# A change to a kernel

A Trainium2 kernel in raw Bass. Each change is traced through the code before it is run; then its result is given, and at the end why.

## The inputs

From the reference program:

~~~python
kernel_name = 'mk_prb_d2_jaxref_r8_9ec310'
~~~

The reference program's inputs, by name, type and shape:

~~~text
L0_attn_x: float32 [2, 1024, 128]
L0_attn_wq: float32 [128, 128]
L0_attn_wk: float32 [128, 128]
L0_attn_wv: float32 [128, 128]
L0_attn_wgq: float32 [128, 64]
L0_attn_wgk: float32 [128, 64]
L0_attn_wgv: float32 [128, 64]
L0_attn_r_out_w: float32 [64, 128]
L0_attn_gate_local_w: float32 [16, 8]
L0_attn_gate_remote_w: float32 [16, 8]
L0_attn_w_out: float32 [128, 128]
L0_ffn_wg: float32 [128, 8]
L0_ffn_w1: float32 [8, 128, 512]
L0_ffn_b1: float32 [8, 512]
L0_ffn_w2: float32 [8, 512, 128]
L0_ffn_b2: float32 [8, 128]
L1_attn_Wq: float32 [128, 128]
L1_attn_bq: float32 [128]
L1_attn_Wk: float32 [128, 128]
L1_attn_bk: float32 [128]
L1_attn_Wv: float32 [128, 128]
L1_attn_bv: float32 [128]
L1_attn_Wo: float32 [128, 128]
L1_attn_bo: float32 [128]
L1_ffn_Wgate: float32 [128, 8]
L1_ffn_bgate: float32 [8]
L1_ffn_W1: float32 [8, 128, 256]
L1_ffn_b1: float32 [8, 256]
L1_ffn_W2: float32 [8, 128, 256]
L1_ffn_b2: float32 [8, 256]
L1_ffn_Wg: float32 [8, 256, 256]
L1_ffn_bg: float32 [8, 256]
L1_ffn_Wl: float32 [8, 256, 256]
L1_ffn_bl: float32 [8, 256]
L1_ffn_W3: float32 [8, 256, 128]
L1_ffn_b3: float32 [8, 128]
~~~

## The kernel

This version passes the check below. Parts that the changes do not touch are left out, as marked.

~~~python
from contextlib import ExitStack
import numpy as np
import concourse.bass as bass
from concourse import mybir
F32 = mybir.dt.float32
BF16 = mybir.dt.bfloat16
I32 = mybir.dt.int32
U32 = mybir.dt.uint32
ALU = mybir.AluOpType
ACT = mybir.ActivationFunctionType
X = mybir.AxisListType.X
P = 128
B, S = 2, 1024
N = B * S
T = N // P
E = 8
WIN = 32
NLAT = 64
CH = 256
NCH = S // CH
NB = CH // WIN
NP2 = NB // 2
UL, UG = 4, 2
U = UL + UG
HD = 8
NQ = N // 512
WARM = (4, 3, 20, 12, 8, 2, 4, 6, 4, 4, 5)
NH = P // HD
VW = HD + 1
NEG = -1e30
F0 = 512
CAP = N // E
J0 = E * CAP // P
F1 = 256
J1 = 2 * N // P + E - 1
W12, WGL, W3 = 2 * F1, 4 * F1, 2 * P
BIAS1 = 4 * F1 + P
WEIGHTS = ["wq", "wk", "wv", "wout", "rout", "Wq", "Wk", "Wv", "Wo"]
COL = {name: 128 * i for i, name in enumerate(WEIGHTS)}
at = 128 * len(WEIGHTS)
for name, width in (("wgq", 64), ("wgk", 64), ("wgv", 64), ("wg", 8), ("Wgate", 8), ("glw", 1), ("grw", 1), ("bq", 1)):
    COL[name] = at
    at += width
NW = at
CF = {}
at = 0
for name, width in (("ident", 128), ("heads", 128), ("heads_hgd", 128), ("ones_row", 128), ("mine", 4), ("head", P // 8), ("iota_e", 8), ("iota_j", J1),
                    ("trash0", J0), ("trash1", J1), ("reset", 128), ("thresholds", 16), ("thresholds_one", E), ("part", 1), ("hi", 2 * T)):
    CF[name] = at
    at += width
NCF = at
CB = {}
at = 0
for name, width in (("before", 128), ("ones", 128), ("iota", 128), ("spread", 128), ("local", 7 * 64), ("first", NCH * 64), ("latent", NCH * 512)):
    CB[name] = at
    at += width
NCB = at
def constants():
    p = np.arange(P)
    f = {"ident": np.eye(P), "heads": p[:, None] // HD == p[None] // HD}
    c = np.arange(P)
    head_of = 4 * (c // 8 % 4) + c // 32
    f["heads_hgd"] = p[:, None] // HD == head_of[None]
    f["mine"] = (p[:, None] // HD % 4 == np.arange(4)[None]) / np.sqrt(np.float32(HD))
    f["ones_row"] = np.ones((P, P))
    f["head"] = p[:, None] // HD == np.arange(P // HD)[None]
    f["iota_e"] = np.broadcast_to(np.arange(E), (P, E))
    f["iota_j"] = np.broadcast_to(np.arange(J1), (P, J1))
    f["trash0"] = N + P * np.arange(J0)[None] + p[:, None]
    f["trash1"] = 2 * N + P * np.arange(J1)[None] + p[:, None]
    f["reset"] = np.broadcast_to(np.arange(P) % T != 0, (P, P))
    f["thresholds"] = np.broadcast_to(P * np.arange(16), (P, 16))
    f["thresholds_one"] = np.ones((P, E))
    f["part"] = p[:, None]
    f["hi"] = np.broadcast_to(1 + np.arange(2 * T), (P, 2 * T))
    b = {"before": p[:, None] < p[None], "ones": np.ones((P, P)), "iota": np.broadcast_to(p, (P, P))}
    i = p[:, None] % WIN
    b["spread"] = p[:, None] == p[None] % WIN
    j = np.arange(64)[None]
    local = (j > i) & (j <= i + WIN)
    b["local"] = np.where(np.tile(local, (1, NB - 1)), 0, NEG)
    b["first"] = np.where(np.concatenate([local & (j >= WIN)] + [local] * (NCH - 1), 1), 0, NEG)
    s = 32 * (np.arange(4 * 512)[None] // 64) + i
    b["latent"] = np.where(np.arange(4 * 512)[None] % 64 <= s // (S // NLAT), 0, NEG)
    cf, cb = np.zeros((P, NCF), np.float32), np.zeros((P, NCB), mybir.dt.np(BF16))
    for src, dst, cols in ((f, cf, CF), (b, cb, CB)):
        for k, v in src.items():
            dst[:, cols[k]:cols[k] + v.shape[1]] = v
    return cf, cb
class Steps:
    def __init__(self, eng, sem):
        self.eng, self.sem, self.n, self.base = eng, sem, 0, 0
    def __call__(self, ins):
        self.mark(ins)
        self.wait()
    def mark(self, ins):
        ins.then_inc(self.sem, 1)
        self.n += 1
    def wait(self, back=0):
        self.eng.wait_ge(self.sem, self.base + (self.n - back))
def turns(eng, step, peel, trips, unroll, total):
    for i in range(peel):
        step(0, i, True)
    with eng.Fori(0, trips) as q:
        for k in range(peel, peel + unroll):
            step(q, k, False)
    for i in range(peel + trips * unroll, total):
        step(0, i, True)
def attention_turns(eng, step):
    turns(eng, step, 1, 3, 2, B * NCH)
def expert_turns(eng, step):
    turns(eng, step, 2, 2, 2, E + 1)
def tile_turns(eng, step):
    turns(eng, step, 4, 8, 4, J1 + 4)
def expert_reader(eng, te):
    loaded = {}
    def expert_of(q, k):
        key = (id(q), k)
        if key not in loaded:
            loaded[key] = (q, eng.value_load(te[0:1, bass.ds(4 * q + k, 1)], min_val=0, max_val=E - 1))
        return loaded[key][1]
    return expert_of
def program(nc, ins, out):
    ctx = ExitStack()
    def sb(name, shape, dt=F32):
        return ctx.enter_context(nc.sbuf_tensor(name, shape, dt))
    def sem(name):
        return ctx.enter_context(nc.semaphore(name))
    def dram(name, rows):
        return nc.dram_tensor(name, [rows, P], F32, kind="Internal").ap()
# ... lines 131 to 133 left out
    with ctx:
        wts, cf, cb = sb("wts", [P, NW]), sb("cf", [P, NCF]), sb("cb", [P, NCB], BF16)
        rows1 = sb("rows1", [P, 3 * P + E])
        x = sb("x", [P, T, P])
        xn = sb("xn", [P, T, P])
# ... lines 139 to 168 left out
        def part(*dims):
            n = int(np.prod(dims))
            ap = shared[:, off[0]:off[0] + n]
            off[0] += n
            return ap
        qd = part(NB, 4, WIN).rearrange("p (b h i) -> p b h i", b=NB, h=4)
        gqd = part(NB, 4, WIN).rearrange("p (b h i) -> p b h i", b=NB, h=4)
        vd_flat, gvd_flat = part(NP2, UL, 2, 4, VW), part(UG, 2, 4, VW)
        vd = vd_flat.rearrange("p (c b h o) -> p c b h o", c=NP2 * UL, b=2, h=4)
        gvd = gvd_flat.rearrange("p (g b h o) -> p g b h o", g=UG, b=2, h=4)
        prob, probT = (part(2, 512).rearrange("p (r n) -> p r n", r=2) for _ in range(2))
        oall_flat = part(U, NB, 4, VW)
        oall = oall_flat.rearrange("p (u b h o) -> p u b h o", u=U, b=NB, h=4)
        att_flat, attT_flat = part(NB, 2, 32), part(NB, 2, 32)
        rmax, rsum = sb("rmax", [P, 2, NB]), sb("rsum", [P, U, NB])
        eg, sg = sb("eg", [P, 2, CH]), sb("sg", [P, 2, CH])
        near, mix = sb("near", [P, CH]), sb("mix", [P, CH])
        we = sb("we", [P, 2, 2 * F0 + 4])
        b2e = sb("b2e", [P, 2, P])
        xg, xgT = sb("xg", [P, 4, P]), sb("xgT", [P, 2 * P])
        hT = sb("hT", [P, 4, 2 * P])
        ysb = sb("ysb", [P, 4, P])
        ig, isc = sb("ig", [P, 4], I32), sb("isc", [P, 4], I32)
        w1s = sb("w1s", [P, E, W12 + WGL + W3])
        kexp, kf = sb("kexp", [P, 4, P]), sb("kf", [P, 4, P])
        vf = sb("vf", [P, 4, P + 1])
        kvx, ksum = sb("kvx", [P, B, P + NH]), sb("ksum", [P, B])
        qe, qf0, qf1, at1, aT = (sb(n, [P, 512]) for n in ("qe", "qf0", "qf1", "at1", "aT"))
        den, rden = sb("den", [P, 2, 2 * NH]), sb("rden", [P, 2, 2 * NH])
        xtT = sb("xtT", [P, 2, P])
        z, zT, oT = (kexp[:].rearrange("p t d -> p (t d)")[:, 0:F1], kexp[:].rearrange("p t d -> p (t d)")[:, F1:],
                     kf[:].rearrange("p t d -> p (t d)")[:, 0:F1])
        zeros, h12, hgl, sil, og = qe, aT, qf0, at1[:, 0:F1], qf1[:].rearrange("p (r f) -> p r f", r=2)
        bank = [ctx.enter_context(nc.psum_tensor(f"bank{i}", [P, 512], F32)) for i in range(8)]
        q_bank, num_bank, qf = (bank[6], bank[5]), (bank[7], bank[0]), (qf0, qf1)
        hidden_bank = (1, 2, 4, 5)
        def w(name, width=P):
            return wts[:, COL[name]:COL[name] + width]
        def c(name, width):
            return cf[:, CF[name]:CF[name] + width]
        def cbf(name, width, start=0):
            return cb[:, CB[name] + start:CB[name] + start + width]
        ident = c("ident", P)
        s_x = [sem(f"x_in{i}") for i in range(4)]
        s_cf, s_cb, s_wts, s_rows1 = sem("f32_constants_in"), sem("bf16_constants_in"), sem("weights_in"), sem("rows1_in")
        s_w1, s_bias1, s_rstd, s_xn2 = sem("w1_in"), sem("bias1_in"), sem("rstd_ready"), sem("xn_ready_by_act")
        dve_own, pool_own = sem("dve_own"), sem("pool_own")
        s_zero, s_y0z, s_xn, s_xt, s_xTs, s_xnd = (sem(n) for n in (
            "buffers_filled", "y0_zeroed", "xn_ready", "x_turned", "xnT_ready", "xn_in_dram"))
        s_lg, s_gin, s_gexp, s_cnt, s_pos, s_posread, s_islo, s_inv, s_route = (sem(n) for n in (
            "logits", "gate_in", "gate_exp", "choices_ready", "positions", "positions_read", "is_lo_ready", "inverse",
            "routed"))
        s_gatew, s_xw, s_sum, s_p1, s_gkv, s_p3, s_p4 = (sem(n) for n in (
            "gate_w_ready", "xw_ready", "sums_ready", "qk_made", "latents_made", "v_made", "gates_made"))
        s_qd, s_gqd, s_kend, s_kT, s_gk, s_vd, s_eg, s_sg = (sem(n) for n in (
            "qd_ready", "gqd_ready", "k_end_kept", "kT_ready", "latents_ready", "vd_ready", "eg_ready", "sg_ready"))
        s_S, s_max, s_sub, s_exp, s_tr, s_pte, s_pv, s_oe = (sem(n) for n in (
            "scores", "maxima", "shifted", "probs", "probs_turned", "probT_ready", "weighted", "weighted_out"))
        s_lgread, s_g1, s_p_att, s_rsum, s_att, s_rem, s_m0read, s_mix, s_proj, s_x1 = (sem(n) for n in (
            "logits_read", "gates_plus_one", "attT_ready", "rsum_ready", "att_ready", "remote_made", "remote_read", "mixed", "projected", "x_added"))
        s_we = [sem(f"we_in{i}") for i in range(2)]
        s_xg = [sem(f"rows_in{i}") for i in range(4)]
        s_ys = [sem(f"rows_out{i}") for i in range(4)]
        s_ig, s_isc, s_index_seen = sem("gather_index"), sem("scatter_index"), sem("index_seen")
        s_tx, s_xgT, s_h, s_gelu, s_y, s_ysb = (sem(n) for n in (
            "rows_turned", "rowsT_ready", "hidden", "gelu_done", "y_made", "y_ready"))
        s_y0 = [sem(f"y0_back{i}") for i in range(4)]
        s_stats, s_quarter, s_last_quarter = (sem(n) for n in ("statistics_ready", "quarter_added", "last_quarter_added"))
        s_hit, s_ids = sem("slot_tile_hit"), sem("high_parts_ready")
        s_bo, s_kv, s_kexp, s_vf, s_kmin, s_kf, s_kvsum, s_kvx = (sem(n) for n in (
            "bo_added", "kv_made", "kexp_ready", "vf_ready", "kexp_clipped", "kf_ready", "kv_summed", "kvx_ready"))
        s_qp, s_qe, s_qf, s_num, s_at, s_aTt, s_aT, s_o1, s_x2 = (sem(n) for n in (
            "q1_made", "qe_ready", "qf_ready", "num_made", "at_ready", "at_turned", "aT_ready", "att1_made", "x2_added"))
        t_x, t_xTs, t_h, t_hb, t_z, t_zT, t_zTs, t_g, t_gb, t_sil, t_o, t_oT, t_oTs, t_y, t_ysb = (
            sem("t_" + n) for n in ("x", "xTs", "h", "hb", "z", "zT", "zTs", "g", "gb", "sil", "o", "oT", "oTs", "y", "ysb"))
        s_yk = [sem(f"y1_back{i}") for i in range(4)]
        s_second, s_res, s_out = sem("second_shares"), sem("result"), sem("out_done")
        block = ctx.enter_context(nc.Block())
        def ids_of(layer):
            n, width = ((T, J0), (2 * T, J1))[layer]
            return ids[:].rearrange("p n a j -> p (n a j)")[:, 0:n * 2 * width].rearrange("p (n a j) -> p n a j", n=n, a=2)
        def x_tile_T(t):
            b, o = divmod(t * P, S)
            return xnT[:, b, WIN + o:WIN + o + P]
        @block.sync
        def _(sp):
            xv = ins["x"].rearrange("(t p) d -> p t d", p=P)
            for i in range(4):
                sp.dma_start(x[:, 4 * i:4 * i + 4, :], xv[:, 4 * i:4 * i + 4, :]).then_inc(s_x[i], 16)
            sp.dma_start(cf[:], ins["cf"]).then_inc(s_cf, 16)
            sp.dma_start(cb[:], ins["cb"]).then_inc(s_cb, 16)
            sp.dma_start(wts[:], ins["wts"]).then_inc(s_wts, 16)
            sp.dma_start(rows1[:], ins["rows1"].partition_broadcast(P)).then_inc(s_rows1, 16)
            xd = xn0_rows.rearrange("(t p) d -> p t d", p=P)
            for i in range(4):
# ... lines 264 to 271 left out
            def biases(e):
                sp.dma_start(bias1[:, e, :], ins["bias1"][:, e, :].partition_broadcast(P)).then_inc(s_bias1, 16)
# ... lines 274 to 300 left out
            ov = out.rearrange("(t p) d -> p t d", p=P)
            for i, done in ((0, 1), (2, 2), (1, None), (3, 3)):
                if done:
                    sp.wait_ge(s_res, done)
                else:
                    sp.wait_ge(s_last_quarter, 3)
                sp.dma_start(ov[:, 4 * i:4 * i + 4, :], x[:, 4 * i:4 * i + 4, :]).then_inc(s_out, 16)
            sp.wait_ge(s_out, 64)
        @block.gpsimd
        def _(pool):
# ... lines 311 to 316 left out
            pool.memset(vf[:, :, P:P + 1], 1.0).then_inc(s_zero, 1)
            pool.memset(kT[:, :, 0:WIN], 0.0).then_inc(s_zero, 1)
            pool.wait_ge(s_zero, 8)
            for blk in range(2):
                rows = slice(64 * blk, 64 * blk + 64)
                pool.memset(vd[rows, :, blk, :, HD], 1.0).then_inc(s_zero, 1)
                pool.memset(gvd[rows, :, blk, :, HD], 1.0).then_inc(s_zero, 1)
            zrows = y0_rows[0:N, :].rearrange("(p r) d -> p (r d)", p=P)
            for i in range(4):
                pool.dma_start(zrows[:, 512 * i:512 * i + 512], zeros[:]).then_inc(s_y0z, 16)
            pool.wait_ge(s_zero, 12)
            pool.wait_ge(s_xTs, 4)
            def windows(q, k, single):
                n = 2 * q + k
                b, start = k % B, (q + k // 2) * CH
                if not single or k:
                    pool.wait_ge(s_p3, n)
                for half in range(2):
                    src = xnT[:, b, WIN * half:].rearrange("p s -> p s")[:, bass.ds(start, CH)]
                    pool.tensor_copy(xw[:, :, WIN * half:WIN * half + WIN], src.rearrange("p (b i) -> p b i", i=WIN)).then_inc(s_xw, 1)
            attention_turns(pool, windows)
            def gather(src, frm, j, k):
                slot_b = k[1] % 4
                pool.tensor_copy(ig[:, slot_b:slot_b + 1], frm[:, bass.ds(j, 1)]).then_inc(s_ig, 1)
                pool.wait_ge(s_ig, k[0] + 1)
                pool.sem_inc(s_index_seen, 1)
                pool.indirect_dma_start(
                    out=xg[:, slot_b, :], out_offset=None, in_=src,
                    in_offset=bass.IndirectOffsetOnAxis(ap=ig[:, slot_b:slot_b + 1].bitcast(U32), axis=0)
                ).then_inc(s_xg[slot_b], 16)
            def scatter(dst, to, j, k):
                slot_b = k[1] % 4
                pool.tensor_copy(isc[:, slot_b:slot_b + 1], to[:, bass.ds(j, 1)]).then_inc(s_isc, 1)
                pool.wait_ge(s_isc, k[0] + 1)
                pool.sem_inc(s_index_seen, 1)
                pool.indirect_dma_start(
                    out=dst, in_=ysb[:, slot_b, :], in_offset=None,
                    out_offset=bass.IndirectOffsetOnAxis(ap=isc[:, slot_b:slot_b + 1].bitcast(U32), axis=0)
                ).then_inc(s_ys[slot_b], 16)
            pool.wait_ge(s_route, 1)
            pool.wait_ge(s_xnd, 64)
            pool.wait_ge(s_y0z, 64)
            for j in range(4):
                gather(xn0_rows, from0, j, (j, j))
            def expert(q, k, single):
                e = 2 * q + k
                if not single or k + 2 < E:
                    pool.wait_ge(s_tx, e + 1)
                    for s in range(2):
                        j = 4 * q + (2 * (k + 2) + s)
                        gather(xn0_rows, from0, j, (j, 2 * (k + 2) + s))
                if not single or k >= 1:
                    for s in range(2):
                        j = 4 * q + (2 * (k - 1) + s)
                        pool.wait_ge(s_ysb, j + 1)
                        scatter(y0_rows, to0, j, (j, 2 * (k - 1) + s))
            expert_turns(pool, expert)
            pool.wait_ge(s_y0[1], 16)
            tiles_ = slice(4, 8)
            pool.tensor_tensor(xn[:, tiles_, :], xn[:, tiles_, :], gate[:, tiles_].unsqueeze(2).broadcast_to([P, 4, P]), ALU.mult).then_inc(s_quarter, 1)
            pool.wait_ge(s_quarter, 1)
            pool.tensor_tensor(x[:, tiles_, :], x[:, tiles_, :], xn[:, tiles_, :], ALU.add).then_inc(s_quarter, 1)
            pool.wait_ge(s_rows1, 16)
            pool.wait_ge(s_xn, 8)
            pool.wait_ge(s_xn2, 8)
            pool.tensor_tensor(x[:], x[:], rows1[:, 2 * P:3 * P].unsqueeze(1).broadcast_to([P, T, P]), ALU.add).then_inc(s_bo, 1)
            pool.wait_ge(s_hit, 1)
            shape = [P, 2 * T, J1]
            pool.tensor_tensor(ids_of(1)[:, :, 0, :], is_hi[:], c("hi", 2 * T).unsqueeze(2).broadcast_to(shape), ALU.mult).then_inc(s_ids, 1)
            pool.wait_ge(s_route, 2)
            pool.wait_ge(s_xnd, 128)
            for j in range(3):
                gather(xn1_rows, from1, j, (J0 + j, j))
            def tile(q, k, single):
                i = 4 * q + k
                if not single or k + 3 < J1:
                    pool.wait_ge(t_x, i)
                    gather(xn1_rows, from1, i + 3, (J0 + i + 3, k + 3))
                if not single or 4 <= k:
                    pool.wait_ge(t_ysb, i - 3)
                    scatter(y1_rows, to1, i - 4, (J0 + i - 4, k - 4))
# ... lines 398 to 400 left out
            first = xnT[:, b, o:o + 512].rearrange("p (t d) -> p t d", d=P)
            pool.tensor_tensor(first, first, w1c[:, tiles_].unsqueeze(2).broadcast_to([P, 4, P]), ALU.mult).then_inc(s_last_quarter, 1)
            pool.wait_ge(s_last_quarter, 1)
            pool.tensor_tensor(x[:, tiles_, :], x[:, tiles_, :], first, ALU.add).then_inc(s_last_quarter, 1)
# ... lines 405 to 408 left out
        def _(act):
            def normalise(layer):
                act.wait_ge(s_rstd, layer + 1)
                for t in range(T):
                    if t % 4 >= 2:
                        last = act.activation(xn[:, t, :], x[:, t, :], ACT.Identity, bias=shift_by[:, t:t + 1], scale=rstd[:, t:t + 1])
                    if t % 4 == 3:
                        last.then_inc(s_xn2, 1)
            def evacuate_xT(layer):
                for i in range(4):
                    b, o = divmod(512 * i, S)
                    act.wait_ge(s_xt, 4 * layer + i + 1)
                    act.copy(xnT[:, b, WIN + o:WIN + o + 512], bank[i % 2][:]).then_inc(s_xTs, 1)
            def gate_exp(layer, n, src):
                act.wait_ge(s_gin, layer + 1)
                act.activation(n, src, ACT.Exp).then_inc(s_gexp, 1)
            normalise(0)
            evacuate_xT(0)
            act.wait_ge(s_cf, 16)
            act.wait_ge(s_zero, 12)
            def queries(n):
                act.wait_ge(s_p1, n + 1)
                for hh in range(4):
                    act.activation(qd[:, :, hh, :], bank[6][:, 0:CH].rearrange("p (b i) -> p b i", i=WIN), ACT.Copy,
                                   scale=c("mine", 4)[:, hh:hh + 1])
                act.copy(qT[:], bank[6][:, 0:CH]).then_inc(s_qd, 1)
            def latent_queries(n):
                for hh in range(4):
                    last = act.activation(gqd[0:64, :, hh, :], bank[7][0:64, CH:2 * CH].rearrange("p (b i) -> p b i", i=WIN),
                                          ACT.Copy, scale=c("mine", 4)[0:64, hh:hh + 1])
                last.then_inc(s_gqd, 1)
            def keys(n, b, end=True):
                if end:
                    act.copy(kT[:, b, 0:WIN], kT[:, b, CH:]).then_inc(s_kend, 1)
                    act.wait_ge(s_kend, n - 1)
                act.copy(kT[:, b, WIN:], bank[6][:, CH:2 * CH]).then_inc(s_kT, 1)
            def latents(n):
                act.wait_ge(s_gkv, n + 1)
                act.activation(gkT[0:64, :], bank[7][0:64, 0:NLAT], ACT.Copy, scale=NLAT / S)
                for blk in range(2):
                    last = act.activation(gvd[64 * blk:64 * blk + 64, :, blk, :, 0:HD],
                                          bank[7][0:64, 64:128].rearrange("p (g h d) -> p g h d", g=UG, h=4), ACT.Copy, scale=NLAT / S)
                last.then_inc(s_gk, 1)
            def gates(n, wait=True):
                act.wait_ge(s_p4, n + 1)
                if wait:
                    act.wait_ge(s_g1, n)
                act.activation(eg[:], bank[7][:].rearrange("p (a c) -> p a c", a=2), ACT.Exp, scale=-1.0).then_inc(s_eg, 1)
            def exponent(un, u):
                act.wait_ge(s_sub, un + (u + 1))
                act.activation(prob[:, u % 2, :], prob[:, u % 2, :], ACT.Exp).then_inc(s_exp, 1)
            def turned(un, u):
                act.wait_ge(s_tr, un + (u + 1))
                act.copy(probT[:, u % 2, :], bank[2 + u % 2][:]).then_inc(s_pte, 1)
            def weighted(un, u):
                act.wait_ge(s_pv, un + (u + 1))
                act.copy(oall_flat.rearrange("p (u n) -> p u n", u=U)[:, u % U, :], bank[4 + u % 2][:, 0:288]).then_inc(s_oe, 1)
            queries(0)
            keys(0, 0, end=False)
            exponent(0, 0)
            exponent(0, 1)
# ... lines 470 to 510 left out
            def expert(q, k, single):
                if single and k >= E:
                    return
                e = 2 * q + k
                for f in range(4):
                    act.wait_ge(s_h, 4 * e + (f + 1))
                    act.activation(hT[:, f, :], bank[hidden_bank[f]][:, 0:2 * P], ACT.Gelu_apprx_tanh,
                                   bias=we[:, k % 2, 2 * F0 + f:2 * F0 + f + 1]).then_inc(s_gelu, 1)
                if not single or k + 1 < E:
                    act.wait_ge(s_tx, e + 2)
                    act.copy(xgT[:], bank[0][:, 0:2 * P]).then_inc(s_xgT, 1)
# ... lines 522 to 524 left out
            def keys_values(g):
                act.wait_ge(s_kv, g + 1)
                if g >= 2:
                    act.wait_ge(s_kvsum, 2 * g - 2)
                kv = bank[g % 2][:].rearrange("p (t c) -> p t c", t=2)
                four = slice(2 * (g % 2), 2 * (g % 2) + 2)
                act.activation(kexp[:, four, :], kv[:, :, 0:P], ACT.Exp).then_inc(s_kexp, 1)
                act.copy(vf[:, four, 0:P], kv[:, :, P:2 * P]).then_inc(s_vf, 1)
            for g in range(T // 2):
# ... lines 534 to 575 left out
        def _(pe):
            pe.wait_ge(s_cf, 16)
            logits_bank, prefix_bank, inverse_bank = (bank[5], bank[4]), (bank[7], bank[5]), (bank[6], bank[4])
            def keep_warm(b, n):
                for _ in range(n):
                    pe.matmul(bank[b][:], cbf("ones", P), cbf("before", 4 * P), start=True, stop=True)
            def logits(layer, name, tiles):
                for t in tiles:
                    pe.wait_ge(s_xTs, 4 * layer + t // 4 + 1)
                    mm = pe.matmul(logits_bank[layer][:, E * t:E * t + E], x_tile_T(t), w(name, E), start=True, stop=True)
                if t == T - 1:
                    mm.then_inc(s_lg, 1)
# ... lines 588 to 603 left out
            def prefix(layer):
                pe.wait_ge(s_cnt, layer + 1)
                pe.matmul(prefix_bank[layer][:, 0:P], cbf("before", P), chosen_bf[:].rearrange("p e t -> p (e t)"), start=True, stop=False)
                pe.matmul(prefix_bank[layer][:, 0:P], cbf("ones", P), earlier_bf[:].rearrange("p e t -> p (e t)"), start=False, stop=True)
                pe.matmul(prefix_bank[layer][:, P:P + E], cbf("ones", P), total_bf[:], start=True, stop=True).then_inc(s_pos, 1)
            def inverse(layer, n, width, done):
                if layer == 1:
                    pe.wait_ge(s_ids, 1)
                for i in range(n):
                    if layer == 1 and i % WARM[9] == 0:
                        keep_warm(2, 1)
                    pe.wait_ge(s_islo, done + i + 1)
                    pe.matmul(inverse_bank[layer][:, 0:2 * width], is_lo[:, i % T, :], ids_of(layer)[:, i, :, :],
                              start=(i == 0), stop=(i == n - 1)).then_inc(s_inv, 1)
# ... lines 618 to 624 left out
            def tokens(n, start, width):
                q, k = n
                return xnT[:, k % B, :][:, bass.ds((q + k // 2) * CH + start, width)]
            def queries_keys(n, m, free=True):
                if free:
                    pe.wait_ge(s_vd, m)
                pe.matmul(M0[:, 0:CH], w("wq"), tokens(n, WIN, CH), start=True, stop=True)
                pe.matmul(M0[:, CH:2 * CH], w("wk"), tokens(n, WIN, CH), start=True, stop=True).then_inc(s_p1, 1)
            def latents(n, m, free=True):
                pe.wait_ge(s_sum, m + 1)
                if free:
                    pe.wait_ge(s_x1, m)
                sums = sumT[:, n[1] % B, :]
                pe.matmul(M1[:, CH:2 * CH], w("wgq"), tokens(n, WIN, CH), start=True, stop=True)
                pe.matmul(M1[0:64, 0:64], w("wgk", 64), sums, start=True, stop=True)
                pe.matmul(M1[0:64, 64:128], sums, w("wgv", 64), start=True, stop=True).then_inc(s_gkv, 1)
            def values(m, half):
                if half == 0:
                    pe.wait_ge(s_xw, 2 * m + 2)
                    pe.wait_ge(s_kT, m + 1)
                for pr in range(2 * half, 2 * half + 2):
                    mm = pe.matmul(M0[:, P * pr:P * pr + P], xw[:, 2 * pr:2 * pr + 2, :].rearrange("p b i -> p (b i)"), w("wv"),
                                   start=True, stop=True)
                if half:
                    mm.then_inc(s_p3, 1)
            def gates(m):
                pe.wait_ge(s_qd, m + 1)
                pe.wait_ge(s_gk, m + 1)
                pe.wait_ge(s_gqd, m + 1)
                for a in range(2):
                    mm = pe.matmul(M1[:, CH * a:CH * a + CH], gate_w[:, a, :], qT[:], start=True, stop=True)
                mm.then_inc(s_p4, 1)
            def scores(n, m, u, early=False):
                ch = n[0] + n[1] // 2
                pe_bank = bank[u % 2]
# ... lines 660 to 676 left out
                for blk in range(NB):
                    q_, k_ = (qd, kT[r:r + 32, n[1] % B, WIN * blk:WIN * blk + 64]) if u < UL else (gqd, gkT[r:r + 32, :])
                    mm = pe.matmul(pe_bank[:, 64 * blk:64 * blk + 64], q_[r:r + 32, blk, :, :].rearrange("p h i -> p (h i)"), k_,
                                   start=False, stop=(blk == NB - 1), skip_group_check=True)
                mm.then_inc(s_S, 1)
            def turn(un, u, early):
                pe.wait_ge(s_exp, un + (u + 1))
                if not early or u >= 2:
                    pe.wait_ge(s_pte, un + (u - 1))
                for pr in range(NP2):
                    mm = pe.transpose(bank[2 + u % 2][:, P * pr:P * pr + P], prob[:, u % 2, P * pr:P * pr + P], ident)
                mm.then_inc(s_tr, 1)
            def weigh(un, m, u, early):
# ... lines 690 to 696 left out
                for pr in range(NP2):
                    v_ = vd[:, UL * pr + u, :, :, :] if u < UL else gvd[:, u - UL, :, :, :]
                    mm = pe.matmul(bank[4 + u % 2][:, 72 * pr:72 * pr + 72], probT[:, u % 2, P * pr:P * pr + P],
                                   v_.rearrange("p b h o -> p (b h o)"), start=True, stop=True)
                mm.then_inc(s_pv, 1)
            def remote(m):
                pe.wait_ge(s_p_att, m)
                pe.matmul(M1[:, 0:CH].rearrange("p (b i) -> p b i", i=32), w("rout"),
                          attT_flat.rearrange("p (b s i) -> p b s i", b=NB, s=2)[:, :, 1, :], start=True, stop=True).then_inc(s_rem, 1)
            def project(m):
                pe.wait_ge(s_mix, m)
                for t in range(2):
                    mm = pe.matmul(M1[:, P * t:P * t + P], mix[:, P * t:P * t + P], w("wout"), start=True, stop=True)
                mm.then_inc(s_proj, 1)
            start = (0, 0)
            queries_keys(start, 0, free=False)
            logits(0, "wg", range(T // 4, T))
            keep_warm(4, WARM[1])
# ... lines 715 to 769 left out
            def turn_rows(j0, k):
                for s in range(2):
                    kb = k[1] + s
                    pe.wait_ge(s_xg[kb % 4], 16 * (k[0] + kb // 4 + 1))
                    mm = pe.transpose(bank[0][:, P * s:P * s + P], xg[:, kb % 4, :], ident)
                mm.then_inc(s_tx, 1)
            keep_warm(0, WARM[2])
# ... lines 777 to 780 left out
            def expert(q, k, single):
# ... lines 782 to 788 left out
                              start=True, stop=True).then_inc(s_h, 1)
                if not single or k + 1 < E:
                    turn_rows(None, (q, 2 * (k + 1)))
                if not single or k:
                    pe.wait_ge(s_ysb, 2 * e)
                for f in range(4):
                    pe.wait_ge(s_gelu, 4 * e + (f + 1))
                    for s in range(2):
                        mm = pe.matmul(bank[(3, 6)[s]][:, 0:P], hT[:, f, P * s:P * s + P],
                                       we[:, k % 2, F0 + P * f:F0 + P * f + P], start=(f == 0), stop=(f == 3))
                        if f == 3:
                            mm.then_inc(s_y, 1)
            expert_turns(pe, expert)
            pe.wait_ge(s_stats, 2)
            keep_warm(2, WARM[3])
            turn_x(1)
            logits(1, "Wgate", range(T - 4, T))
            def keys_values(g):
                if g >= 2:
                    pe.wait_ge(s_kf, g - 1)
                    pe.wait_ge(s_vf, g - 1)
                pe.matmul(bank[g % 2][:].rearrange("p (t c) -> p t c", t=2)[:, :, 0:P], c("ones_row", P)[0:1, :],
                          rows1[0:1, 0:P].unsqueeze(1).broadcast_to([1, 2, P]), start=True, stop=False, skip_group_check=True)
                for t in range(2):
                    mm = pe.matmul(bank[g % 2][:, 2 * P * t:2 * P * t + 2 * P], x_tile_T(2 * g + t), w("Wk", 2 * P),
                                   start=False, stop=(t == 1), skip_group_check=True)
                mm.then_inc(s_kv, 1)
            def sum_kv(g):
                pe.wait_ge(s_kf, g + 1)
                for t in range(2 * g, 2 * g + 2):
                    pe.matmul(bank[2 + g // 4][:, 0:P + 1], kf[:, t % 4, :], vf[:, t % 4, :],
                              start=(t % 8 == 0), stop=(t % 8 == 7)).then_inc(s_kvsum, 1)
            pe.wait_ge(s_rows1, 16)
            for g in range(T // 2):
                keys_values(g)
                if g:
                    sum_kv(g - 1)
                if g < 2:
                    keep_warm(6, WARM[6])
                if g == 1:
                    prefix(1)
            sum_kv(T // 2 - 1)
            for i in range(NQ + 3):
                if i < NQ:
                    if i >= 2:
                        pe.wait_ge(s_qe, i - 1)
                    b, o = divmod(512 * i, S)
                    pe.matmul(q_bank[i % 2][:], w("Wq"), xnT[:, b, WIN + o:WIN + o + 512], start=True, stop=True).then_inc(s_qp, 1)
                if i == 1:
                    keep_warm(4, WARM[7])
                if 1 <= i <= NQ:
                    m = i - 1
                    pe.wait_ge(s_qf, m + 1)
                    pe.wait_ge(s_kvx, m // 2 + 1)
# ... lines 843 to 851 left out
                if 2 <= i <= NQ + 1:
# ... lines 853 to 856 left out
                    for t in range(4):
                        mm = pe.transpose(bank[1][:, P * t:P * t + P], at1[:, P * t:P * t + P], ident)
                    mm.then_inc(s_aTt, 1)
                if i == 2:
                    inverse(1, 2 * T, J1, T)
                    keep_warm(2, WARM[8])
                if i == NQ + 2:
                    pe.wait_ge(s_xg[0], 16 * (J0 // 4 + 1))
                    pe.transpose(bank[6][:, 0:P], xg[:, 0, :], ident).then_inc(t_x, 1)
                if i >= 3:
                    m = i - 3
# ... lines 868 to 874 left out
            def weights(e, start, width):
                return w1s[:].rearrange("p e c -> p (e c)")[:, bass.ds(e * (W12 + WGL + W3) + start, width)]
            expert_of = expert_reader(pe, te)
            def tile(q, k, single):
# ... lines 879 to 881 left out
                if not single or 1 <= k <= J1:
                    pe.wait_ge(t_z, i)
                    for a in range(2):
                        mm = pe.transpose(bank[2][:, P * a:P * a + P], z[:, P * a:P * a + P], ident)
                    mm.then_inc(t_zT, 1)
                if not single or 3 <= k < J1 + 3:
                    pe.wait_ge(t_o, i - 2)
                    for a in range(2):
                        mm = pe.transpose(bank[3][:, P * a:P * a + P], og[:, (k - 3) % 2, P * a:P * a + P], ident)
                    mm.then_inc(t_oT, 1)
                if not single or k < J1:
                    pe.wait_ge(t_xTs, i + 1)
                if not single or k + 1 < J1:
                    pe.wait_ge(s_xg[(k + 1) % 4], 16 * (q + J0 // 4 + (k + 1) // 4 + 1))
                    pe.transpose(bank[6][:, 0:P], xg[:, (k + 1) % 4, :], ident).then_inc(t_x, 1)
                if not single or k < J1:
                    pe.matmul(bank[0][:], xtT[:, k % 2, :], weights(expert_of(q, k), 0, W12), start=True, stop=True).then_inc(t_h, 1)
# ... lines 899 to 914 left out
        def _(dve):
            own = Steps(dve, dve_own)
            def tt(o, a, b_, op):
                own(dve.tensor_tensor(o, a, b_, op))
            def ts(o, a, s1, op1, s2=None, op2=None):
                own(dve.tensor_scalar(o, a, s1, s2, op1, *(() if op2 is None else (op2,))))
            def stt(o, a, s, b_, op1, op2):
                own(dve.scalar_tensor_tensor(o, a, s, b_, op1, op2))
            def reduce(o, a, op):
                own(dve.tensor_reduce(o, a, X, op))
            def over_e(ap):
                return ap.unsqueeze(2).broadcast_to([P, T, E])
            def over_t(ap):
                return ap.unsqueeze(1).broadcast_to([P, T, E])
            def norm(layer):
                for i in ((0, 1, 2, 3), (0, 2, 3, 1))[layer]:
# ... lines 931 to 950 left out
                for t in range(T):
                    if t % 4 < 2:
                        last = dve.tensor_scalar(xn[:, t, :], x[:, t, :], mv[:, t, 0:1], rstd[:, t:t + 1], ALU.subtract, ALU.mult)
                        own.mark(last) if t % 4 < 1 else last.then_inc(s_xn, 1)
            def best(m, ident_, one_hot):
                reduce(m, lg[:], ALU.max)
                tt(ta[:], lg[:], over_e(m), ALU.is_lt)
                stt(ta[:], ta[:], float(E), over_t(c("iota_e", E)), ALU.mult, ALU.add)
                reduce(ident_, ta[:], ALU.min)
                tt(one_hot, over_t(c("iota_e", E)), over_e(ident_), ALU.is_equal)
            def count(layer, choices):
                own(dve.tensor_copy(chosen[:].rearrange("p e t -> p t e"), choices))
                own(dve.tensor_tensor_scan(upto[:].rearrange("p e t -> p (e t)"), c("reset", P),
                                           chosen[:].rearrange("p e t -> p (e t)"), 0.0, ALU.mult, ALU.add))
                own.mark(dve.tensor_copy(chosen_bf[:], chosen[:]))
                own.mark(dve.tensor_copy(total_bf[:], upto[:, :, T - 1]))
                own.mark(dve.tensor_tensor(earlier_bf[:], upto[:], chosen[:], ALU.subtract))
                own.wait()
                dve.sem_inc(s_cnt, 1)
            def positions(layer):
                dve.wait_ge(s_pos, layer + 1)
                own(dve.tensor_copy(pos[:].rearrange("p e t -> p (e t)"), (bank[7], bank[5])[layer][:, 0:P]))
                dve.sem_inc(s_posread, 1)
            def own_position(one_hot, o):
                tt(ta[:], one_hot, pos[:].rearrange("p e t -> p t e"), ALU.mult)
                reduce(o, ta[:], ALU.add)
# ... lines 977 to 995 left out
            def one_hot_slots(done, n):
                lo_n = lo[:].rearrange("p k t -> p (k t)")
                for i in range(n):
                    if i >= T:
                        dve.wait_ge(s_inv, done + i - T + 1)
                    dve.tensor_scalar(is_lo[:, i % T, :], cbf("iota", P), lo_n[:, i:i + 1], None, ALU.is_equal).then_inc(s_islo, 1)
            def invert(layer, done, n, width, trash, frm, to):
                dve.wait_ge(s_inv, done + n)
                own(dve.tensor_copy(inv[:, :, 0:width], (bank[6], bank[4])[layer][:, 0:2 * width].rearrange("p (a j) -> p a j", a=2)))
                stt(ra[:, 0:width], inv[:, 0, 0:width], float(P), inv[:, 1, 0:width], ALU.mult, ALU.add)
                ts(rocc[:, 0:width], ra[:, 0:width], float(P), ALU.is_ge)
                stt(rb[:, 0:width], ra[:, 0:width], float(P), trash, ALU.subtract, ALU.subtract)
                tt(rb[:, 0:width], rb[:, 0:width], rocc[:, 0:width], ALU.mult)
                own.mark(dve.tensor_tensor(to, rb[:, 0:width], trash, ALU.add))
                ts(ra[:, 0:width], ra[:, 0:width], float(P), ALU.subtract, 0.0, ALU.max)
                ts(rb[:, 0:width], ra[:, 0:width], float(N), ALU.is_ge, float(-N), ALU.mult)
                tt(frm, ra[:, 0:width], rb[:, 0:width], ALU.add)
                dve.sem_inc(s_route, 1)
# ... lines 1014 to 1016 left out
            own.mark(dve.tensor_scalar(gate_w[:, 0, :], c("heads_hgd", P), w("glw", 1), None, ALU.mult))
            own.mark(dve.tensor_scalar(gate_w[:, 1, :], c("heads_hgd", P), w("grw", 1), None, ALU.mult))
            own.wait()
            dve.sem_inc(s_gatew, 1)
            def choose_expert():
                dve.wait_ge(s_lg, 1)
                dve.tensor_copy(lg[:].rearrange("p t e -> p (t e)"), bank[5][:, 0:T * E]).then_inc(s_lgread, 1)
                dve.wait_ge(s_lgread, 1)
                best(m1[:], id1[:], oh[:])
                tt(ta[:], lg[:], over_e(m1[:]), ALU.subtract)
                dve.sem_inc(s_gin, 1)
                count(0, oh[:])
            def place():
                dve.wait_ge(s_gexp, 1)
                reduce(esum[:], tb[:], ALU.add)
                own(dve.reciprocal(gate[:], esum[:]))
                own_position(oh[:], own_pos[:])
                ts(keep[:], own_pos[:], float(CAP), ALU.is_lt)
                tt(gate[:], gate[:], keep[:], ALU.mult)
                stt(slot[:, 0, :], id1[:], float(CAP), own_pos[:], ALU.mult, ALU.add)
                ts(keep[:], keep[:], float(-2 * N), ALU.mult, float(2 * N), ALU.add)
                tt(slot[:, 0, :], slot[:, 0, :], keep[:], ALU.add)
# ... lines 1039 to 1041 left out
            def sums(q, k, m):
                start = (q + k // 2) * CH
                dst = sumT[:, k % B, :][:, bass.ds((q + k // 2) * 16, 16)]
                src = xnT[:, k % B, WIN:][:, bass.ds(start, CH)].rearrange("p (n k) -> p n k", k=S // NLAT)
                dve.tensor_reduce(dst, src, X, ALU.add).then_inc(s_sum, 1)
            def values(m):
                dve.wait_ge(s_p3, m + 1)
                for blk in range(2):
                    rows = slice(64 * blk, 64 * blk + 64)
                    last = dve.tensor_copy(vd[rows, :, blk, :, 0:HD], bank[6][rows, :].rearrange("p (c h d) -> p c h d", h=4, d=HD))
                last.then_inc(s_vd, 1)
            def shift(un, u, early=False):
                s3 = bank[u % 2][:].rearrange("p (b j) -> p b j", j=64)
                dve.wait_ge(s_S, un + (u + 1))
                if not early or u >= 2:
                    dve.wait_ge(s_tr, un + (u - 1))
                dve.tensor_reduce(rmax[:, u % 2, :], s3, X, ALU.max).then_inc(s_max, 1)
                dve.wait_ge(s_max, un + (u + 1))
                dve.tensor_tensor(prob[:, u % 2, :].rearrange("p (b j) -> p b j", j=64), s3,
                                  rmax[:, u % 2, :].unsqueeze(2).broadcast_to([P, NB, 64]), ALU.subtract).then_inc(s_sub, 1)
            def own_sums(m):
                dve.wait_ge(s_oe, m * U)
                for hh in range(4):
                    rows = slice(32 * hh, 32 * hh + 32)
                    last = dve.reciprocal(rsum[rows, :, :], oall[rows, :, :, hh, HD])
                last.then_inc(s_rsum, 1)
            def own_columns(m):
                dve.wait_ge(s_rsum, m)
                for hh in range(4):
                    rows = slice(32 * hh, 32 * hh + 32)
                    last = dve.tensor_tensor(att[rows, :, 0:8 * U].rearrange("p b (u d) -> p u b d", d=HD), oall[rows, :, :, hh, 0:HD],
                                             rsum[rows, :, :].unsqueeze(3).broadcast_to([32, U, NB, HD]), ALU.mult)
                last.then_inc(s_att, 1)
                dve.wait_ge(s_att, m)
                dve.transpose(attT_flat, att_flat).then_inc(s_p_att, 1)
            def near_part(m):
                dve.wait_ge(s_p_att, m)
                dve.wait_ge(s_sg, m)
                dve.tensor_tensor(near[:].rearrange("p (b i) -> p b i", i=32), attT[:, :, 0, :],
                                  sg[:, 0, :].rearrange("p (b i) -> p b i", i=32), ALU.mult)
            def mixed(m):
                dve.wait_ge(s_rem, m)
                dve.tensor_tensor(mix[:], bank[7][:, 0:CH], sg[:, 1, :], ALU.mult).then_inc(s_m0read, 1)
                dve.wait_ge(s_m0read, m)
                dve.tensor_tensor(mix[:], mix[:], near[:], ALU.add).then_inc(s_mix, 1)
            def onto_stream(q, k):
                q, k = (q - 1, k + 1) if k == 0 else (q, k - 1)
                m = 2 * q + k
                dve.wait_ge(s_proj, m + 1)
                xs = x[:, bass.ds((q + k // 2) * 2 + (k % B) * (S // P), 2), :]
                dve.tensor_tensor(xs, xs, bank[7][:, 0:CH].rearrange("p (t d) -> p t d", d=P), ALU.add).then_inc(s_x1, 1)
# ... lines 1093 to 1097 left out
            def attend(q, k, single):
# ... lines 1099 to 1125 left out
                dve.wait_ge(s_eg, m + 1)
                dve.tensor_scalar(sg[:], eg[:], 1.0, None, ALU.add).then_inc(s_g1, 1)
                if after:
                    shift(un, 6)
# ... lines 1130 to 1146 left out
            def expert(q, k, single):
                if single and k >= E:
                    return
                for s in range(2):
                    j, kb = 4 * q + (2 * k + s), 2 * k + s
                    dve.wait_ge(s_y, j + 1)
                    if not single or k >= 2:
                        dve.wait_ge(s_ys[kb % 4], 16 * (q + kb // 4))
                    dve.tensor_tensor(ysb[:, kb % 4, :], bank[(3, 6)[s]][:, 0:P], b2e[:, k % 2, :], ALU.add).then_inc(s_ysb, 1)
# ... lines 1156 to 1161 left out
            norm(1)
            dve.wait_ge(s_rows1, 16)
            dve.wait_ge(s_lg, 2)
            tt(lg[:], bank[4][:, 0:T * E].rearrange("p (t e) -> p t e", e=E), over_t(rows1[:, 3 * P:3 * P + E]), ALU.add)
            def keys(g):
                four = slice(2 * (g % 2), 2 * (g % 2) + 2)
                dve.wait_ge(s_kexp, g + 1)
                dve.tensor_scalar(kexp[:, four, :], kexp[:, four, :], 1.0, None, ALU.min).then_inc(s_kmin, 1)
                dve.wait_ge(s_kmin, g + 1)
                dve.wait_ge(s_vf, g + 1)
                kv = bank[g % 2][:].rearrange("p (t c) -> p t c", t=2)
                dve.scalar_tensor_tensor(kf[:, four, :], kv[:, :, 0:P], 0.0, kexp[:, four, :], ALU.max, ALU.add).then_inc(s_kf, 1)
            best(m1[:], id1[:], oh[:])
            stt(lg[:], oh[:], NEG, lg[:], ALU.mult, ALU.add)
# ... lines 1176 to 1206 left out
            for b_ in range(B):
                sums_ = bank[2 + b_]
                dve.wait_ge(s_kvsum, 8 * b_ + 8)
                own(dve.tensor_copy(ksum[:, b_:b_ + 1], sums_[:, P:P + 1]))
                stt(kvx[:, b_, 0:P], rows1[:, P:2 * P], ksum[:, b_:b_ + 1], sums_[:, 0:P], ALU.mult, ALU.add)
                own.mark(dve.tensor_tensor(kvx[:, b_, 0:P], kvx[:, b_, 0:P], c("heads", P), ALU.mult))
                own(dve.tensor_scalar(kvx[:, b_, P:], c("head", NH), ksum[:, b_:b_ + 1], None, ALU.mult))
# ... lines 1214 to 1246 left out
            def bias(e, start, width):
                return shared[:, bass.ds(e * BIAS1 + start, width)]
# ... lines 1249 to 1284 left out
def kernel(**inputs):
# ... lines 1286 to 1299 left out
    def chunks(m, n):
        return m.reshape(E, n, P, -1).transpose(0, 2, 1, 3).reshape(E, P, -1)
# ... lines 1302 to 1305 left out
    rows1 = np.concatenate([a["L1_attn_bk"], a["L1_attn_bv"], a["L1_attn_bo"], a["L1_ffn_bgate"]]).reshape(1, -1)
# ... lines 1307 to 1311 left out
    ins = {k: nc.dram_tensor(f"in_{k}", v.shape, mybir.dt.from_np(v.dtype), kind="ExternalInput").ap() for k, v in arrays.items()}
    out = nc.dram_tensor("out", (N, P), F32, kind="ExternalOutput").ap()
# ... lines 1314 to 1317 left out
~~~

## The check

Each version is built for the chip and then run in the instruction-level simulator with its race detector on. The run must end, and the outputs must be finite and agree with the reference within bounds. A version can fail by a data race, a semaphore race, a deadlock, NaN or inf, wrong values, a read of memory that it has not written, or a refusal by the build. The simulator fills memory that was never written with NaN and refuses most reads of bytes that still belong to an earlier tile.

## Change 1, to the kernel above

~~~diff
--- before.py
+++ after.py
@@ -44,7 +44,7 @@
 NW = at
 CF = {}
 at = 0
-for name, width in (("ident", 128), ("heads", 128), ("heads_hgd", 128), ("ones_row", 128), ("mine", 4), ("head", P // 8), ("iota_e", 8), ("iota_j", J1),
+for name, width in (("ident", 128), ("heads", 128), ("heads_hgd", 128), ("mine", 4), ("head", P // 8), ("iota_e", 8), ("iota_j", J1),
                     ("trash0", J0), ("trash1", J1), ("reset", 128), ("thresholds", 16), ("thresholds_one", E), ("part", 1), ("hi", 2 * T)):
     CF[name] = at
     at += width
@@ -62,7 +62,6 @@
     head_of = 4 * (c // 8 % 4) + c // 32
     f["heads_hgd"] = p[:, None] // HD == head_of[None]
     f["mine"] = (p[:, None] // HD % 4 == np.arange(4)[None]) / np.sqrt(np.float32(HD))
-    f["ones_row"] = np.ones((P, P))
     f["head"] = p[:, None] // HD == np.arange(P // HD)[None]
     f["iota_e"] = np.broadcast_to(np.arange(E), (P, E))
     f["iota_j"] = np.broadcast_to(np.arange(J1), (P, J1))
@@ -192,6 +191,7 @@
         w1s = sb("w1s", [P, E, W12 + WGL + W3])
         kexp, kf = sb("kexp", [P, 4, P]), sb("kf", [P, 4, P])
         vf = sb("vf", [P, 4, P + 1])
+        bk_parts, bk_high, bk_mid = (sb(n, [P, P], BF16) for n in ("bk_parts", "bk_high", "bk_mid"))
         kvx, ksum = sb("kvx", [P, B, P + NH]), sb("ksum", [P, B])
         qe, qf0, qf1, at1, aT = (sb(n, [P, 512]) for n in ("qe", "qf0", "qf1", "at1", "aT"))
         den, rden = sb("den", [P, 2, 2 * NH]), sb("rden", [P, 2, 2 * NH])
@@ -233,6 +233,7 @@
         s_tx, s_xgT, s_h, s_gelu, s_y, s_ysb = (sem(n) for n in (
             "rows_turned", "rowsT_ready", "hidden", "gelu_done", "y_made", "y_ready"))
         s_y0 = [sem(f"y0_back{i}") for i in range(4)]
+        s_parts = sem("bk_parts_ready")
         s_stats, s_quarter, s_last_quarter = (sem(n) for n in ("statistics_ready", "quarter_added", "last_quarter_added"))
         s_hit, s_ids = sem("slot_tile_hit"), sem("high_parts_ready")
         s_bo, s_kv, s_kexp, s_vf, s_kmin, s_kf, s_kvsum, s_kvx = (sem(n) for n in (
@@ -335,6 +336,22 @@
                     src = xnT[:, b, WIN * half:].rearrange("p s -> p s")[:, bass.ds(start, CH)]
                     pool.tensor_copy(xw[:, :, WIN * half:WIN * half + WIN], src.rearrange("p (b i) -> p b i", i=WIN)).then_inc(s_xw, 1)
             attention_turns(pool, windows)
+            bk, left, left2 = rows1[:, 0:P], kexp[:, 0, :], kexp[:, 1, :]
+            pool.wait_ge(s_rows1, 16)
+            for n, (o, a, b_) in enumerate(((bk_high[:], bk, None), (left, bk, bk_high[:]), (bk_mid[:], left, None),
+                                            (left2, left, bk_mid[:]), (bk_parts[:], None, None))):
+                if n:
+                    pool.wait_ge(s_parts, n)
+                if a is None:
+                    pool.memset(o, 0.0).then_inc(s_parts, 1)
+                elif b_ is None:
+                    pool.tensor_copy(o, a).then_inc(s_parts, 1)
+                else:
+                    pool.tensor_tensor(o, a, b_, ALU.subtract).then_inc(s_parts, 1)
+            for n, (row, src) in enumerate(((0, bk_high), (32, bk_mid), (64, left2))):
+                pool.wait_ge(s_parts, 5 + n)
+                pool.tensor_copy(bk_parts[row:row + 1, :], src[row:row + 1, :]).then_inc(s_parts, 1)
+            pool.wait_ge(s_parts, 8)
             def gather(src, frm, j, k):
                 slot_b = k[1] % 4
                 pool.tensor_copy(ig[:, slot_b:slot_b + 1], frm[:, bass.ds(j, 1)]).then_inc(s_ig, 1)
@@ -807,8 +824,8 @@
                 if g >= 2:
                     pe.wait_ge(s_kf, g - 1)
                     pe.wait_ge(s_vf, g - 1)
-                pe.matmul(bank[g % 2][:].rearrange("p (t c) -> p t c", t=2)[:, :, 0:P], c("ones_row", P)[0:1, :],
-                          rows1[0:1, 0:P].unsqueeze(1).broadcast_to([1, 2, P]), start=True, stop=False, skip_group_check=True)
+                pe.matmul(bank[g % 2][:].rearrange("p (t c) -> p t c", t=2)[:, :, 0:P], cbf("ones", P),
+                          bk_parts[:].unsqueeze(1).broadcast_to([P, 2, P]), start=True, stop=False, skip_group_check=True)
                 for t in range(2):
                     mm = pe.matmul(bank[g % 2][:, 2 * P * t:2 * P * t + 2 * P], x_tile_T(2 * g + t), w("Wk", 2 * P),
                                    start=False, stop=(t == 1), skip_group_check=True)
@@ -818,7 +835,7 @@
                 for t in range(2 * g, 2 * g + 2):
                     pe.matmul(bank[2 + g // 4][:, 0:P + 1], kf[:, t % 4, :], vf[:, t % 4, :],
                               start=(t % 8 == 0), stop=(t % 8 == 7)).then_inc(s_kvsum, 1)
-            pe.wait_ge(s_rows1, 16)
+            pe.wait_ge(s_parts, 8)
             for g in range(T // 2):
                 keys_values(g)
                 if g:
~~~

### Trace

1. The diff, in order.
 - CF list: `ones_row` (128 fp32 columns) goes, so later CF offsets shift down by 128.
 - `constants()`: the matching `f["ones_row"]` goes.
 - SBUF: `bk_parts, bk_high, bk_mid`, each [128,128] bf16, are added.
 - Semaphore `s_parts` is added.
 - Pool, after `attention_turns(pool, windows)`: five chained instructions, three one-row copies and waits, touching `rows1`, `kexp[:, 0, :]`, `kexp[:, 1, :]` and the new tensors.
 - PE `keys_values`: the bias matmul takes `cbf("ones", P)` and `bk_parts` in place of `ones_row` and `rows1`; banks 0 and 1.
 - PE: `pe.wait_ge(s_rows1, 16)` becomes `pe.wait_ge(s_parts, 8)`.

2. CF layout. The list and the dictionary lose the same name, and `dst[:, cols[k]:...]` runs over the dictionary's keys, so no key lacks a column. `NCF` sizes both the host array and `cf`, so both shrink by 512 bytes per partition. The printed readers go through `c(name, width)`. The only printed reader of `ones_row` is the replaced matmul. No printed line in the left-out ranges' neighbourhood hints at another reader; those lines are unseen.

3. Space and semaphores. The new tensors take 3 × 256 = 768 bytes per partition and `cf` gives back 512, a growth of 256 bytes. The whole total cannot be formed, since allocations are left out. The printed semaphores come to about 130 including the new one, against the 256 on the core, of which some are reserved.

4. The Pool chain's counts. The first loop has n = 0 to 4.
 - n=0: copy bk to `bk_high`, no wait on `s_parts`, count reaches 1.
 - n=1: wait 1, `left = bk - bk_high`, 2.
 - n=2: wait 2, `bk_mid = bf16(left)`, 3.
 - n=3: wait 3, `left2 = left - bk_mid`, 4.
 - n=4: wait 4, memset `bk_parts`, 5.
 Second loop: waits 5, 6 and 7 precede copies that raise the count to 6, 7 and 8, and the last wait is for 8. Every earlier increment is needed by each wait, and only Pool increments `s_parts`. No wait can be met by an alternative set. Could a Q7 core run ahead of another? The Trainium skill's GPSIMD page warns that Pool instructions are no barrier between cores; here every dependent pair has a completion wait between, so that hazard is absent.

5. Are the sources written? `rows1` is filled by `ins["rows1"].partition_broadcast(P)` with `s_rows1` += 16, and Pool waits for 16 before the first copy. The host concatenates `L1_attn_bk` first, so `rows1[:, 0:P]` is bk on all 128 partitions. `bk_high`, `left`, `bk_mid` and `left2` are therefore complete on all partitions, including rows 0, 32 and 64. `bk_parts` is zeroed everywhere before the three rows are put in, so the 128-row contraction meets no NaN.

6. Does the row loop index properly? `(0, bk_high)`, `(32, bk_mid)`, `(64, left2)`: each source row is sliced at the same partition as its destination, so nothing must cross partitions. `left2` is fp32 and converts to bf16 in `tensor_copy`. Start partitions are 0, 32 and 64 with one row each. All operands lie in SBUF, which Pool can reach. The mixed fp32 and bf16 subtraction writes fp32, so no low-precision accumulated result arises; the skill shows no rule against differing input dtypes.

7. Is `kexp` free as scratch at that time? Its printed users are ACT `keys_values` (`kexp[:, four, :]`), DVE `keys`, and the aliases `z` and `zT` for the layer-1 expert tiles. `zeros` is `qe`, not `kexp`. The first trip of ACT waits `s_kv >= 1`. PE raises `s_kv` with the second of the group's x matmuls, which stand behind `pe.wait_ge(s_parts, 8)`. Count 8 includes Pool's last copy from `left2`. Thus ACT's write to slots 0 and 1 at g=0 follows all of Pool's accesses; a middle trip, g=4, and the last, g=7, come later still. DVE waits `s_kexp`, which is further down. `z` writes need layer-1 tiles, after attention. The scratch is closed off by that chain.

8. The removed wait. After the change does PE still read `rows1`? The replaced operand `rows1[0:1, 0:P]` was its only printed PE use. DVE and Pool keep their own `s_rows1` waits. `s_parts >= 8` in any case implies that Pool saw `s_rows1` at 16.

9. The other new operand, `cbf("ones", P)`. `prefix(0)` and `keep_warm` already read `cb` on PE before this place; the printed start shows only `pe.wait_ge(s_cf, 16)`, and PE's wait on `s_cb` would lie in left-out lines 588 to 603 or near. Independently, the expert phase depends on `prefix(0)` and the routing made from it, so PE's `cb` access is established in the passing kernel long before. Nothing writes `cb` afterwards.

10. Shapes and arithmetic. Stationary is [128,128] bf16 ones, moving is `bk_parts[:].unsqueeze(1).broadcast_to([P, 2, P])`, 256 columns with a zero step on the middle dimension. Output is `bank[g % 2]` seen as (2,256) with columns 0:128 of each. out[p,t,c] is the sum over k of bk_parts[k,c] = high + mid + low. Each bf16 carries 8 significant bits, so three give about 24, near fp32. Both operands are bf16, so one instruction does not mix widths; PSUM accumulates in fp32.

11. Accumulation bits. The bias matmul with `start=True` clears the whole 2 KiB bank over all four quadrants, since M = 128, and sets bits for columns 0-127 and 256-383. The x matmul for t=0 writes 0-255: it adds on 0-127 and overwrites 128-255. For t=1 it covers 256-511 likewise. The old matmul, K=1 but M=128, cleared the same region, so V columns get no stale addend. The waits `s_kf` and `s_vf` at g - 1 still guard bank reuse: at g=2, both need 1, meaning bank 0 was read by DVE and ACT.

12. Deadlock and neighbours. Pool's added block needs only `s_rows1`, raised by a load issued at the start, and its own counts. It sits after `windows` and before `pool.wait_ge(s_route, 1)`. PE reaches its `s_parts` wait only after layer-0 experts, which themselves need Pool's gathers issued after this block. No cycle arises.

13. Python names. The loop variables `n, o, a, b_, row, src` live in Pool's function. `gather` takes `src` as a parameter, `windows` sets its own `n`. Later `first = xnT[:, b, o:o + 512]` uses `b, o`; `b` had no outer printed assignment before, so lines 398 to 400 must assign it, most naturally with `o`. A stale `o` from the loop would have had to be undefined in the passing version.

14. Weighing. No fault was found on the printed lines. The riskiest new access is the use of `kexp` as Pool scratch, closed by `pe.wait_ge(s_parts, 8)` ahead of the matmul that raises `s_kv`. Remaining doubt is an unseen reader of `ones_row` and tight SBUF. The forecast is a pass.

Verdict before the run: it passes the check (chance of passing: 88 in 100).

### Result

The version passed the check.

## Why change 1 passed

A near version failed with a data race:

~~~text
RaceCondition: Serialization hazard (Pool instruction with Q7 core 0 reading SBUF partitions 32-47 then Pool instruction with Q7 core 2 reading SBUF partitions 32-47): the earlier instruction is Pool instruction #44 and engine Pool is only synchronized with Pool instructions through #42 when the current instruction issues; two Q7 cores both reading, or both writing, the same 16 SBUF partitions at the same time can corrupt data and hang the Pool engine (seen on trn2 hardware). Make the Pool engine wait for the earlier instruction's completion before it issues the current one.
Earlier instruction:
[cut]
~~~

From that version to this one:

~~~diff
--- before.py
+++ after.py
@@ -349,7 +349,8 @@
                 else:
                     pool.tensor_tensor(o, a, b_, ALU.subtract).then_inc(s_parts, 1)
-            pool.wait_ge(s_parts, 5)
-            for row, src in ((0, bk_high), (32, bk_mid), (64, left2)):
+            for n, (row, src) in enumerate(((0, bk_high), (32, bk_mid), (64, left2))):
+                pool.wait_ge(s_parts, 5 + n)
                 pool.tensor_copy(bk_parts[row:row + 1, :], src[row:row + 1, :]).then_inc(s_parts, 1)
+            pool.wait_ge(s_parts, 8)
             def gather(src, frm, j, k):
                 slot_b = k[1] % 4
~~~

The easiest place to break was the three one-row copies on Pool, `bk_parts[row:row + 1, :]` with rows 0, 32 and 64. In a Pool compute instruction the Q7 cores are counted from the operand's start partition. The copy starting at 32 therefore has core 0 read partitions 32-47's slice, and the one at 64 puts core 0 on 64-79. A later instruction starting at 0 gives those slices to cores 2 and 4.

The near version waited only for `pool.wait_ge(s_parts, 5)`, which covers everything through the `memset`. Its message fits: synchronized through #42 (likely the memset), earlier instruction #44 (likely the row 32 copy). The second party is likely the first gather's `pool.tensor_copy(ig[...], frm[...])`, which starts at 0. The waits on `s_route`, `s_xnd` and `s_y0z` in between say nothing about the copies. The rule, that two cores must not both read or both write the same 16 partitions at once, comes from the message.

Here `pool.wait_ge(s_parts, 8)` completes all three copies before Pool goes on. The wait for 5 separates the `memset` from the first copy, and those for 6 and 7 separate the copies. Those for 6 and 7 look unneeded against this hazard, since each one-row copy uses only core 0. The older start-64 memsets of `vd` and `gvd` have the same protection in `pool.wait_ge(s_zero, 12)`.

On a chip. No chip run of this version is shown, and a pass in the simulator leaves that open.

The trace in hindsight. The forecast was right. Step 4 recorded the deciding fact, "the last wait is for 8", but gave it no purpose. It treated only dependent pairs, where a core reads what another wrote. The near failure needs no data dependence: two cores merely read the same 16 partitions. Step 6 checked that rows match and did not ask which core serves them. So the trace reached the pass without closing the largest risk, and step 14 named `kexp` as the riskiest access instead.

Step 3's count of about 130 semaphores recounts to 130. Steps 2, 9 and 13 leaned on left-out lines: another reader of `ones_row`, where PE waits for `s_cb`, and where `b` is assigned. The clean build and run settle these doubts, as well as the SBUF total.

To carry over. When Pool instructions starting at a partition such as 32 or 64 are added, check that a wait or an explicit drain on Pool covers their completion before its next instruction with another start partition in which a different Q7 core also reads, or also writes, the same 16 partitions, even if the two share no data.
